# A change to a kernel

A Trainium2 kernel in raw Bass. Each change is traced through the code before it is run; then its result is given, and at the end why.

## The inputs

From the reference program:

~~~python
kernel_name = 'mk_conv_seq_d2_conv_nchw512_r4_d43c47'
~~~

The reference program's inputs, by name, type and shape:

~~~text
x: float32 [2, 128, 56, 56]
L0_conv_w_qs: float32 [128, 128]
L0_conv_b_qs: float32 [128]
L0_conv_w_vs: float32 [128, 128]
L0_conv_b_vs: float32 [128]
L0_conv_mix_w: float32 [2, 16]
L0_conv_w_out: float32 [128, 128]
L0_conv_bn_gamma: float32 [128]
L0_conv_bn_beta: float32 [128]
L1_conv_gamma: float32 [1, 128, 1, 1]
L1_conv_w_qkv: float32 [384, 128]
L1_conv_w_out: float32 [128, 128]
L1_conv_cpb_w0: float32 [32, 2]
L1_conv_cpb_b0: float32 [32]
L1_conv_cpb_w1: float32 [32, 32]
L1_conv_cpb_b1: float32 [32]
L1_conv_cpb_w2: float32 [8, 32]
L1_conv_cpb_b2: float32 [8]
~~~

## The kernel

This version passes the check below. Parts that the changes do not touch are left out, as marked.

~~~python
import numpy as np
import concourse.bass as bass
from concourse import mybir
from contextlib import ExitStack
F32, F16, BF16 = mybir.dt.float32, mybir.dt.float16, mybir.dt.bfloat16
ALU, ACT, AX = mybir.AluOpType, mybir.ActivationFunctionType, mybir.AxisListType
NB, C, H, W = 2, 128, 56, 56
N = H * W
HP = H // 2
NP = HP * HP
QB = 8 * W
ROWS8 = H // 8
QT = 2 * W
TILES = QB // QT
QT0 = 128
HD = 16
D = 2 * H - 1
DR = D + 1
TROWS = 4
TC = TROWS * D
ROUNDS = DR // (4 * TROWS)
BROWS = H + 7
MROWS = H + 6
SPLIT = 31
HALF = NP // 2
INV_BN = float(np.float32(1.0) / np.sqrt(np.float32(1.0 + 1e-5)))
LN_EPS = 1e-5
MAXROW = 48
QW, KW, VW, OW, BV, BQ, BK, WG = 0, 256, 512, 576, 704, 768, 770, 772
C_ID, C_SEL, C_FLIP, C_ONE, C_QM, C_KM, C_MEAN, C_EPS, CW = 0, 128, 132, 188, 189, 191, 193, 321, 322
# ... lines 31 to 41 stand in the diff
    def __init__(self, i):
        self.i = i
        self.biased = i >= FIRST1
        groups = GROUPS1 if self.biased else GROUPS0
        k = i - FIRST1 if self.biased else i
        self.group = i // ROWS8
        self.b, self.g, self.u = k // (groups * ROWS8), k // ROWS8 % groups, k % ROWS8
        self.tiles = 28 if self.biased else 7
        self.keys = 128 if self.biased else QT
        if self.biased:
            self.work = [(p, t, c) for p in range(2) for t in range(TILES) for c in range(7)]
            return
# ... lines 54 to 60 stand in the diff
BASE = [0]
for unit in UNITS:
# ... lines 63 to 68 stand in the diff
        self.jobs = {(s, w): [] for s in range(-PRE, LAST + POST) for w in "ab"}
        self.deal_pairs()
        self.place_jobs()
        self.number()
    def start(self, i):
        return BASE[i] if i >= 0 else -7
    def window(self, unit):
        first, end = self.start(unit.i - 1) - 1, BASE[unit.i] - 1
        if not unit.biased and 0 < unit.u < ROWS8 - 1:
            return (first, end - 1) if unit.u % 2 else (first - 1, end)
# ... lines 79 to 107 stand in the diff
                at = BASE[first.i - 3]
                put(at, "b", "k", group, 0, 0)
                put(at + 2, "b", "k", group, 1, 0)
                put(at + 4, "b", "v", group, 0)
# ... lines 112 to 116 left out
        for b in range(NB):
            first = FIRST1 + b * GROUPS1 * ROWS8
            steps = range(BASE[first - 6], BASE[first - 4])
            for n in range(7):
                at = steps[2 * n * len(steps) // 14]
                put(at, "b", "m", b, n)
                put(at + 1, "b", "w", b, n)
    def number(self):
        self.ring, self.nth = {}, {}
# ... lines 126 to 133 stand in the diff
    def add(self, job, count):
        self.ring[job] = len(self.order)
        kind = "stack" if job[0] in "qk" else job[0]
        self.nth[job] = count.get(kind, 0)
        count[kind] = self.nth[job] + 1
        self.order.append(job)
    def last(self, kind, match):
        return max(self.nth[j] + 1 for j in self.order if j[0] in kind and match(j))
PLAN = Plan()
def bank_of(job):
    return RING0 + PLAN.ring[job] % RING
def build(nc, x, small, mixes, consts, wg0, wg1, out):
    ctx = ExitStack()
    with ctx:
        def sb(name, shape, dt=F32):
            return ctx.enter_context(nc.sbuf_tensor(name, shape, dt))
        def sem(name):
            return ctx.enter_context(nc.semaphore(name))
        src = [sb(f"src{b}", [C, N]) for b in range(NB)]
        xacc = sb("xacc", [C, NB * N])
        cst = sb("cst", [128, CW])
        sml = sb("sml", [128, SW])
        bar = sb("bar", [128, BW])
        pi = sb("pi", [128, 8])
        wg = [sb(f"wg{k}", [128, WG]) for k in range(2)]
# ... lines 159 to 170 stand in the diff
        maxes0 = sb("maxes0", [QT0, 2, 4, 4, 2])
        maxes1 = sb("maxes1", [QT, 2, TILES, 2, 7])
        negmax0 = sb("negmax0", [QT0, 2, 4, 128], F16)
        negmax1 = sb("negmax1", [QT, 2, TILES, 128], F16)
        sums = [sb(f"sums{k}", [128, QB]) for k in range(2)]
# ... lines 176 to 182 stand in the diff
        mstage = sb("mstage", [128, 2, 2, MROWS * W], BF16)
        P = ctx.enter_context(nc.psum_tensor("P", [128, 8, 512], F32))
        early = mstage[:, :, :, :].rearrange("p a s n -> p (a s n)").bitcast(F32)
        pooled = [early[:, 0:NP], early[:, 4100:4100 + NP]]
        mix = early[:, 800:800 + 1024]
# ... lines 188 to 193 stand in the diff
        lots = flat[:, 3 * ROUNDS * TC:3 * ROUNDS * TC + 10 * 448].bitcast(F32).rearrange("p (a n) -> p a n", n=448)
        keys0 = [keys[1][:, 0, k * NP:(k + 1) * NP] for k in range(2)]
        vals0 = [vals[1][:, 7 * k:7 * k + 7, :, :] for k in range(2)]
        t_hi = nc.dram_tensor("t_hi", (8, DR * D), F16)
        t_lo = nc.dram_tensor("t_lo", (8, DR * D), F16)
        t_bf = nc.dram_tensor("t_bf", (8, DR * D), BF16)
        g_bias = nc.dram_tensor("g_bias", (8, QT, D * W), F16)
        g_max = nc.dram_tensor("g_max", (8, QT, (D - 1) * W), BF16)
        d_den = nc.dram_tensor("d_den", (4, QB), F32)
        d_rden = nc.dram_tensor("d_rden", (4, QB), F32)
        small_loaded, mix_loaded, x_loaded = sem("small_loaded"), sem("mix_loaded"), [sem("x_loaded0"), sem("x_loaded1")]
        wg_loaded, wg_ready, wout_ready = [sem("wg_loaded0"), sem("wg_loaded1")], sem("wg_ready"), sem("wout_ready")
        blank, marks_loaded = sem("blank"), sem("marks_loaded")
        cleared, xacc_made = sem("cleared"), sem("xacc_made")
        pool_steps, pooled_made = [sem("pool_steps0"), sem("pool_steps1")], sem("pooled_made")
        pos_made, pos_steps, logs_made = sem("pos_made"), sem("pos_steps"), sem("logs_made")
        net_mm, net_act, net_dve = sem("net_mm"), sem("net_act"), sem("net_dve")
# ... lines 211 to 217 stand in the diff
        scores_made, max_done, neg_made = sem("scores_made"), sem("max_done"), [sem("neg_made0"), sem("neg_made1")]
        neg_turned, shifted = sem("neg_turned"), sem("shifted")
        st_made, exp_done, pv_done = sem("st_made"), sem("exp_done"), sem("pv_done")
        sums_made, den_out, den_in, rden_made, rden_out, rden_in = (sem(n) for n in (
            "sums_made", "den_out", "den_in", "rden_made", "rden_out", "rden_in"))
        scaled_made, yproj, added = sem("scaled_made"), sem("yproj"), sem("added")
        upper_in, upper_free, lower_in, lower_free = (
            sem("upper_in"), sem("upper_free"), sem("lower_in"), sem("lower_free"))
        mbias_in = [sem("mbias_in0"), sem("mbias_in1")]
        out_stored = sem("out_stored")
# ... lines 228 to 234 stand in the diff
            if job[0] == "q":
                unit = UNITS[job[1]]
                return src[unit.b][:, unit.u * QB:(unit.u + 1) * QB], job[2], QB
            first = UNITS[job[1] * ROWS8]
            if first.biased:
                return src[first.b][:, job[2] * QB:(job[2] + 1) * QB], job[3], QB
            return pooled[first.b][:, job[2] * HALF:(job[2] + 1) * HALF], 0, HALF
        def group_of(job):
            return UNITS[job[1]].group if job[0] in "qso" else job[1]
        def is_biased(group):
            return group >= NB * GROUPS0
# ... lines 246 to 248 left out
        def load_group(eng, group):
            k = group % 2
            if is_biased(group):
                eng.dma_start(wg[k][:, :], wg1[(group - NB * GROUPS0) % GROUPS1]).then_inc(wg_loaded[k], 16)
                return
            packed = wg0[group % GROUPS0]
            eng.dma_start(wg[k][:, :], packed).then_inc(wg_loaded[k], 16)
            for s in range(4):
                p, r = s // 2, s % 2
                eng.dma_start(quarter[k][32 * s:32 * s + 24, :], packed[64 * r:64 * r + 24, BQ + p:BK + p + 1])\
                    .then_inc(wg_loaded[k], 16)
# ... lines 260 to 330 left out
        def _(pool):
# ... lines 332 to 341 left out
            G.memset(vals0[0], 1.0)
            G.memset(vals0[1], 1.0).then_inc(cleared, 1)
            def scale_weights(group):
                k = group % 2
# ... lines 346 to 386 stand in the diff
                own = pool_steps[1]
                pool.wait_ge(x_loaded[b], 16)
                pool.wait_ge(pooled_made, 1)
                G.tensor_tensor(tall, img[:, :, 0::2], img[:, :, 1::2], ALU.add).then_inc(own, 1)
                pool.wait_ge(own, 1)
                G.tensor_tensor(tall[:, :, 1:HP], tall[:, :, 1:HP], img[:, :, 1:W - 2:2], ALU.add).then_inc(own, 1)
# ... lines 393 to 397 left out
                G.tensor_scalar(pooled[b], pooled[b], 1.0 / 9.0, None, ALU.mult).then_inc(own, 1)
                pool.wait_ge(own, 5)
                G.tensor_scalar(px[:, 0, :], px[:, 0, :], 1.5, None, ALU.mult).then_inc(own, 1)
                pool.wait_ge(own, 6)
                G.tensor_scalar(px[:, :, 0], px[:, :, 0], 1.5, None, ALU.mult).then_inc(pooled_made, 1)
# ... lines 403 to 437 stand in the diff
            def free(job):
                n = PLAN.ring[job] - RING
                if n < 0:
                    return
                last = PLAN.order[n]
                count = PLAN.nth[last] + 1
# ... lines 444 to 450 stand in the diff
                    pe.wait_ge(shifted, count)
                elif last[0] == "o":
                    pe.wait_ge(added, count)
                elif last[0] == "n":
                    pe.wait_ge(net_act, count)
                elif last[0] == "m":
                    pe.wait_ge(ln_cent, count)
                elif last[0] == "w":
                    pe.wait_ge(ln_own, count)
                elif last[1] == 0:
# ... lines 461 to 488 stand in the diff
                if n >= 2:
                    pe.wait_ge(exp_done, n - 1)
                if kt == 0:
                    pe.wait_ge(shifted, 1 + PLAN.nth["s", unit.i, p if unit.biased else 0])
                for r in range(2):
                    if unit.biased:
                        rows = slice(64 * r, 64 * r + 49)
                        mm(P[:, 2 * p + r, 0:QB], keys[unit.group % 2][rows, p, kt * 128:(kt + 1) * 128],
                           q_two[unit.i % 2][rows, p, :], start=True, stop=False, skip_group_check=True)
                    else:
                        rows = slice(32 * (2 * p + r), 32 * (2 * p + r) + 25)
                        last = mm(P[0:QT, 2 * p + r, 0:QB], keys0[unit.group % 2][rows, kt * QT:(kt + 1) * QT],
                                  q_two[unit.i % 2][rows, 0, :], start=True, stop=True, skip_group_check=True)
                if not unit.biased:
                    last.then_inc(st_made, 1)
            def biases(s, p):
                unit, kt = STEPS[s]
                nth = unit.i - FIRST1 + 1
                if kt == 0 and p == 0:
                    pe.wait_ge(upper_in, 16 * nth)
                if H - 2 - 2 * kt in (SPLIT - 1, SPLIT - 2) and p == 0:
                    pe.wait_ge(lower_in, 16 * nth)
                for r in range(2):
                    for e in range(2):
                        at = (H - 1 - 2 * kt - e) * W
                        last = mm(P[64 * e:64 * e + W, 2 * p + r, 0:QB], flip[:, :],
                                  bstage[0:QT, 2 * p + r, at:at + QB], start=False, stop=True, skip_group_check=True)
                last.then_inc(st_made, 1)
# ... lines 517 to 569 left out
            def turn_maxima(job):
# ... lines 571 to 581 left out
                else:
# ... lines 583 to 585 left out
                    for t in range(unit.wide):
                        size, at = unit.queries(t), unit.tile0 + t * QT0
                        width = min(size, QB - at)
                        last = mm(P[:, bank, at:at + width], negmax0[0:size, i % 2, t, :], eye16[0:size, 0:width],
                                  start=False, stop=True, skip_group_check=True)
                last.then_inc(neg_turned, 1)
            def project_out(job):
                _, j = job
                unit = UNITS[j]
                if not unit.biased:
# ... lines 596 to 602 stand in the diff
                r, depth = NET[n]
                o = P[:, bank_of(job), 0:TC]
                if depth:
                    pe.wait_ge(net_dve, NET_HIDDEN.index((r, depth - 1)) + 1)
# ... lines 607 to 609 left out
                else:
# ... lines 611 to 613 left out
                    rows = posq[:, 4 * r:4 * r + 4].unsqueeze(2).broadcast_to([128, TROWS, D])
# ... lines 615 to 643 left out
            def beside(s, w):
                for job in PLAN.jobs[s, w]:
                    if job[0] in "qk":
                        project(job)
                    elif job[0] == "v":
                        project_values(job)
                    elif job[0] == "s":
                        turn_maxima(job)
                    elif job[0] == "o":
                        project_out(job)
                    elif job[0] == "n":
                        network(job)
                    elif job[0] == "x":
                        mixture(job)
                    else:
                        moment(job)
# ... lines 660 to 679 stand in the diff
        def _(act):
            A = nc.scalar.activation
            act.wait_ge(small_loaded, 32)
            def residual(b):
                act.wait_ge(x_loaded[b], 16)
                A(xacc[:, b * N:(b + 1) * N], src[b][:, :], ACT.Identity, bias=sml[:, S_BETA:S_BETA + 1]).then_inc(xacc_made, 1)
            act.wait_ge(pos_steps, 1)
            A(pos[:, 2, :], pos[:, 1, :], ACT.Ln, bias=1.0).then_inc(logs_made, 1)
            def exponentials(s, p):
                unit, kt = STEPS[s]
                kr = unit.keys
                act.wait_ge(st_made, 2 * s + p + 1)
# ... lines 692 to 711 stand in the diff
                A(q_two[i % 2][:, p, :], P[:, bank_of(job), 0:QB], ACT.Copy).then_inc(shifted, 1)
            def network(job):
                n = job[1]
# ... lines 715 to 730 left out
            def moment(job):
# ... lines 732 to 738 left out
                else:
                    act.wait_ge(ln_var, nth + 1)
                    if nth:
                        act.wait_ge(ln_done, nth)
                    A(lnt[:, 1, :], P[:, bank_of(job), 0:QB], ACT.Ln, bias=cst[:, C_EPS:C_EPS + 1]).then_inc(ln_own, 1)
                    act.wait_ge(ln_own, nth + 1)
                    A(lnt[:, 1, :], lnt[:, 1, :], ACT.Exp, scale=-0.5).then_inc(ln_inv, 1)
# ... lines 746 to 752 stand in the diff
                        network(job)
                    elif job[0] == "x":
                        mixture(job)
                    elif job[0] in "mw":
                        moment(job)
# ... lines 758 to 771 left out
        def _(dve):
            V = nc.vector
            def pool_source(b):
# ... lines 775 to 784 left out
                V.tensor_tensor(px[:, 1:HP, :], px[:, 1:HP, :], tall[:, 1:H - 2:2, :], ALU.add).then_inc(own, 1)
                dve.wait_ge(own, 4)
                V.tensor_scalar(pooled[b], pooled[b], 1.0 / 9.0, None, ALU.mult).then_inc(own, 1)
                dve.wait_ge(own, 5)
# ... lines 789 to 852 stand in the diff
                    else:
                        mixture_end()
            def place_values(job):
                _, group, m = job
# ... lines 857 to 860 left out
                for e in range(2 if biased else 1):
                    size = W if biased else QT
                    rows = slice(64 * e, 64 * e + size)
# ... lines 864 to 915 left out
            def centre(job):
                _, b, n = job
# ... lines 918 to 920 left out
            def normed(job):
                _, b, n = job
                cols = slice(n * QB, (n + 1) * QB)
                dve.wait_ge(ln_inv, ROWS8 * b + n + 1)
                V.scalar_tensor_tensor(out=src[b][:, cols], in0=src[b][:, cols], scalar=sml[:, S_GLN:S_GLN + 1],
# ... lines 926 to 933 stand in the diff
                    elif job[0] == "o":
                        add_up(job)
                    elif job[0] == "m":
                        centre(job)
                    elif job == ("x", 1):
                        mixture_begin(job)
                        waiting.append(job)
# ... lines 941 to 948 left out
            dve.wait_ge(pos_made, 1)
            V.scalar_tensor_tensor(out=pos[:, 1, :], in0=pos[:, 0, :], scalar=-1.0, in1=pos[:, 0, :],
                                   op0=ALU.mult, op1=ALU.max).then_inc(pos_steps, 1)
# ... lines 952 to 960 stand in the diff
                        dve.wait_ge(x_loaded[b], 16)
                        V.tensor_reduce(out=bar[:, B_SUM + b:B_SUM + b + 1], in_=src[b][:, :], op=ALU.add, axis=AX.X)\
                            .then_inc(sums_of_x, 1)
                if s == -2:
                    dve.wait_ge(logs_made, 1)
                    dve.wait_ge(pos_steps, 2)
                    V.tensor_tensor(pos[:, 4, :], pos[:, 2, :], pos[:, 3, :], ALU.mult).then_inc(pos_steps, 1)
                    dve.wait_ge(pos_steps, 3)
                    for j in range(4):
                        q = slice(32 * j, 32 * j + 32)
# ... lines 971 to 980 stand in the diff
    from concourse import mybir as _mybir
    from concourse.bass_utils import run_bass_kernel_spmd as _run
    a = {k: _np.asarray(v) for k, v in inputs.items()}
    f = _np.float32
    def pack(wq, bq, wk, bk, wv, bv, wo, groups, heads_of, width, part_of):
        blocks = 48 // width if width == 16 else 4
        w = _np.zeros((groups, 128, WG), f)
        for g in range(groups):
            for s in range(4):
                h, part, p, r = heads_of(g, s), part_of(s), s // 2, s % 2
                rows = slice(h * 16 + part * width, h * 16 + part * width + width)
# ... lines 992 to 1049 left out
    args = [nc.dram_tensor(n, v.shape, _mybir.dt.from_np(v.dtype), kind="ExternalInput").ap() for n, v in arrays.items()]
    args.append(nc.dram_tensor("out_0", (NB, C, N), _mybir.dt.float32, kind="ExternalOutput").ap())
# ... lines 1052 to 1054 left out
~~~

## The check

Each version is built for the chip and then run in the instruction-level simulator with its race detector on. The run must end, and the outputs must be finite and agree with the reference within bounds. A version can fail by a data race, a semaphore race, a deadlock, NaN or inf, wrong values, a read of memory that it has not written, or a refusal by the build. The simulator fills memory that was never written with NaN and refuses most reads of bytes that still belong to an earlier tile.

## Change 1, to the kernel above

~~~diff
--- before.py
+++ after.py
@@ -31,11 +31,11 @@
 S_W0Y, S_W0X, S_W1, S_W2, S_B0, S_B1, S_B2, S_WQ, S_BQ, S_GBN, S_BETA, S_GLN, SW = (
     0, 128, 256, 384, 512, 513, 514, 515, 643, 644, 645, 646, 647)
 B_SUM, B_MEAN, B_LOG, B_TOP, B_EXP, B_DEN, B_GBN, BW = 0, 2, 4, 20, 28, 44, 52, 53
-A_Q, A_K, A_QM, A_KM, AW = 0, 2, 4, 6, 8
+A_Q, A_K, AW = 0, 2, 4
 NET = [(step - depth, depth) for step in range(ROUNDS + 2) for depth in (2, 1, 0) if 0 <= step - depth < ROUNDS]
 NET_HIDDEN = [layer for layer in NET if layer[1] < 2]
 RING, RING0, PV = 3, 4, 7
-PRE, POST = 14, 16
+PRE, POST = 14, 14
 GROUPS0, GROUPS1 = 4, 2
 FIRST1 = NB * GROUPS0 * ROWS8
 class Unit:
@@ -54,7 +54,7 @@
         self.wide = 3 + (self.u + 1) % 2
         self.tile0 = QT0 // 2 * (self.u % 2)
         self.slot = 2 * ((4 * self.group + self.u // 2) % 2) + self.u % 2
-        self.work = [(p, t, c) for t in range(self.wide) for c in range(2) for p in (1, 0)]
+        self.work = [(t, c) for t in range(self.wide) for c in range(2)]
     def queries(self, t):
         return QT0 // 2 if self.u == ROWS8 - 1 and t == 3 else QT0
 UNITS = [Unit(i) for i in range(FIRST1 + NB * GROUPS1 * ROWS8)]
@@ -63,6 +63,7 @@
     BASE.append(BASE[-1] + unit.tiles)
 STEPS = [(unit, kt) for unit in UNITS for kt in range(unit.tiles)]
 LAST = len(STEPS)
+HALVES = (2, 3, 0, 1)
 class Plan:
     def __init__(self):
         self.pairs = {(s, w): [] for s in range(-PRE, LAST + POST) for w in "ab"}
@@ -79,29 +80,29 @@
         return first - (not unit.biased and unit.u > 0), end
     def deal_pairs(self):
         for unit in UNITS:
-            places = [(s, w) for s in range(*self.window(unit)) for w in "ab"]
+            places = [(s, w) for s in range(*self.window(unit)) for w in ("ab" if unit.biased else "a")]
             for k, what in enumerate(unit.work):
-                self.pairs[places[k * len(places) // len(unit.work)]].append((unit, k, *what))
+                self.pairs[places[k * len(places) // len(unit.work)]].append((unit, k, what))
     def place_jobs(self):
         put = lambda s, w, *job: self.jobs[s, w].append(job)
         for n in range(2):
-            put(-12, "ab"[n], "k", 0, n, 0)
-        put(-11, "a", "v", 0, 0)
+            put(-13 + n, "b", "k", 0, n, 0)
+        put(-11, "b", "v", 0, 0)
         for unit in UNITS:
             i = unit.i
-            at = self.start(i - 1) - (3 if unit.biased else 6 if unit.u % 2 else 4)
+            at = self.start(i - 1) - (4 if unit.biased else 6) + (i == 0)
             for p in range(2 if unit.biased else 1):
                 put(at, "b", "q", i, p)
             if unit.biased:
                 put(BASE[i] - 10 if i > FIRST1 else BASE[i] - 1, "a", "s", i, 0)
                 put(BASE[i] - 1, "a", "s", i, 1)
             else:
-                put(BASE[i] - 1, "a", "s", i, 0)
-            put(BASE[i + 1] + (8 if i >= FIRST1 else 7), "b", "o", i)
+                put(BASE[i] - 1, "b", "s", i, 0)
+            put(BASE[i + 1] + (10 if i >= FIRST1 else 9), "b", "o", i)
         for n in range(len(NET)):
             put(n, "b", "n", n)
-        put(2, "a", "x", 0)
-        put(4, "a", "x", 1)
+        put(2, "b", "x", 0)
+        put(4, "b", "x", 1)
         for group in range(1, len(UNITS) // ROWS8):
             first = UNITS[group * ROWS8]
             if not first.biased:
@@ -126,8 +127,8 @@
         self.order, count = [], {}
         for s in range(-PRE, LAST + POST):
             for w in "ab":
-                for unit, k, p, t, c in self.pairs[s, w]:
-                    for r in range(2):
+                for unit, k, what in self.pairs[s, w]:
+                    for r in range(2 if unit.biased else 4):
                         self.add(("c", unit.i, k, r), count)
                 for job in self.jobs[s, w]:
                     self.add(job, count)
@@ -159,12 +160,12 @@
         biases = [sb(f"biases{k}", [128, AW]) for k in range(2)]
         quarter = [sb(f"quarter{k}", [128, 3]) for k in range(2)]
         marks = sb("marks", [128, 4])
-        narrow = [sb(f"narrow{k}", [128, 2, 4, 32]) for k in range(2)]
         keys = [sb(f"keys{k}", [128, 2, 28 * 128], F16) for k in range(2)]
         vals = [sb(f"vals{k}", [128, 28, 4, HD + 1]) for k in range(2)]
         q_stack = sb("q_stack", [128, 4, QB], F16)
         q_two = [sb(f"q_two{k}", [128, 2, QB], F16) for k in range(2)]
-        high = sb("high", [128, 2, QB], F16)
+        projected = sb("projected", [128, 2, QB])
+        high = sb("high", [128, QB], F16)
         eye16 = sb("eye16", [128, 128], F16)
         probs = sb("probs", [128, 3, 4, QB])
         junk = sb("junk", [QT, 4, QB], BF16)
@@ -176,7 +177,6 @@
         den = sb("den", [QT, 4, TILES])
         rden = sb("rden", [QT, 4, TILES])
         rwide = sb("rwide", [128, QB])
-        scaled = sb("scaled", [128, QB])
         flip = sb("flip", [QT, W], F16)
         lnt = sb("lnt", [128, 2, QB])
         bstage = sb("bstage", [128, 4, BROWS * W], F16)
@@ -188,6 +188,7 @@
         pos = early[:, 1824:1824 + 5 * DR].rearrange("p (a n) -> p a n", n=DR)
         tall = early[:, 2400:2400 + H * HP].rearrange("p (y x) -> p y x", x=HP)
         posq = early[:, 4000:4000 + 4 * ROUNDS]
+        narrow = [early[:, 5000 + 256 * k:5256 + 256 * k].rearrange("p (a s j) -> p a s j", a=2, j=32) for k in range(2)]
         flat = bstage[:, :, :].rearrange("p s n -> p (s n)")
         tab_hi, tab_lo = flat[:, 0:ROUNDS * TC], flat[:, ROUNDS * TC:2 * ROUNDS * TC]
         tab_bf = flat[:, 2 * ROUNDS * TC:3 * ROUNDS * TC].bitcast(BF16)
@@ -211,7 +212,7 @@
         table_made, table_stored, spread = sem("table_made"), sem("table_stored"), sem("spread")
         sums_of_x, pi_mm, pi_act, pi_dve, pi_made = (
             sem("sums_of_x"), sem("pi_mm"), sem("pi_act"), sem("pi_dve"), sem("pi_made"))
-        proj_made, high_made, stacked = sem("proj_made"), sem("high_made"), sem("stacked")
+        proj_made, copied, high_made, stacked = (sem(n) for n in ("proj_made", "copied", "high_made", "stacked"))
         vproj, vals_made = sem("vproj"), sem("vals_made")
         ln_mean, ln_cent, ln_sq, ln_var, ln_own, ln_inv, ln_done = (sem(n) for n in (
             "ln_mean", "ln_cent", "ln_sq", "ln_var", "ln_own", "ln_inv", "ln_done"))
@@ -228,7 +229,7 @@
         ident = eye16[0:QT, 0:QT]
         q_flat = q_stack[:, :, :].rearrange("k a n -> k (a n)")
         mean = cst[:, C_MEAN:C_MEAN + 128]
-        IDLE0 = PLAN.last("k", lambda j: j[1] < NB * GROUPS0)
+        IDLE0 = PLAN.last("qk", lambda j: j[1] < (FIRST1 if j[0] == "q" else NB * GROUPS0))
         def key_columns(group, p, n, rows):
             return keys[group % 2][rows, p, n * 512:(n + 1) * 512].rearrange("k (a c) -> k a c", c=64)[:, :, 0:W]
         def stack_source(job):
@@ -346,41 +347,73 @@
                 pool.wait_ge(wg_loaded[k], loads(group))
                 if is_biased(group):
                     qb, kb, n = wg[k][:, BQ:BQ + 2], wg[k][:, BK:BK + 2], 2
-                    qm, km, one = (cst[:, c:c + 1] for c in (C_QM + 1, C_KM + 1, C_ONE))
+                    one = cst[:, C_ONE:C_ONE + 1]
                     G.tensor_scalar(wg[k][:, KW:KW + 256], wg[k][:, KW:KW + 256], HD ** -0.5, None, ALU.mult)
                 else:
                     qb, kb, n = quarter[k][:, 0:1], quarter[k][:, 2:3], 1
-                    qm, km, one = (marks[:, c:c + 1] for c in (0, 2, 3))
+                    one = marks[:, 3:4]
                     blocks = wg[k][:, QW:QW + 512].rearrange("c (s j) -> c s j", j=64)
                     G.tensor_scalar(narrow[k][:, 0, :, 0:24], blocks[:, 0:4, 0:24], 1.0, None, ALU.mult)
                     G.tensor_scalar(narrow[k][:, 1, :, 0:24], blocks[:, 4:8, 0:24], HD ** -0.5, None, ALU.mult)
                 G.tensor_scalar(biases[k][:, A_Q:A_Q + n], qb, 1.0, None, ALU.mult)
-                G.tensor_scalar(biases[k][:, A_K:A_K + n], kb, HD ** -0.5, one, ALU.mult, ALU.add)
-                G.tensor_scalar(biases[k][:, A_QM:A_QM + n], qb, qm, None, ALU.mult)
-                G.tensor_scalar(biases[k][:, A_KM:A_KM + n], kb, HD ** -0.5, km, ALU.mult, ALU.mult).then_inc(wg_ready, 1)
+                G.tensor_scalar(biases[k][:, A_K:A_K + n], kb, HD ** -0.5, one, ALU.mult, ALU.add).then_inc(wg_ready, 1)
             def weigh_output(group):
                 first = UNITS[group * ROWS8]
                 k, at = group % 2, 2 * first.g + first.b
                 pool.wait_ge(pi_made, 1)
                 G.tensor_scalar(wg[k][:, OW:OW + 128], wg[k][:, OW:OW + 128], pi[:, at:at + 1], None, ALU.mult)\
                     .then_inc(wout_ready, 1)
-            def normalise(j):
-                pool.wait_ge(sums_made, j + 1)
-                pool.dma_start(d_den[:, :], sums[j % 2][HD:128:32, :]).then_inc(den_out, 16)
-                pool.wait_ge(den_out, 16 * (j + 1))
-                pool.dma_start(den[:, :, :], d_den[:, :].rearrange("s (p a) -> p s a", a=TILES)).then_inc(den_in, 16)
-                pool.wait_ge(rden_made, j + 1)
-                pool.dma_start(d_rden[:, :].rearrange("s (p a) -> p s a", a=TILES), rden[:, :, :]).then_inc(rden_out, 16)
-                pool.wait_ge(rden_out, 16 * (j + 1))
-                if j:
-                    pool.wait_ge(scaled_made, j)
-                for s in range(4):
-                    pool.dma_start(rwide[32 * s:32 * s + 32, :], d_rden[s:s + 1, :].broadcast_to([32, QB]))\
-                        .then_inc(rden_in, 16)
-                pool.wait_ge(rden_in, 64 * (j + 1))
-                if j:
-                    pool.wait_ge(yproj, j)
-                G.tensor_tensor(scaled[:, :], sums[j % 2][:, :], rwide[:, :], ALU.mult).then_inc(scaled_made, 1)
+            def normalise(s):
+                if s - 1 in BASE[1:]:
+                    j = BASE.index(s - 1) - 1
+                    pool.wait_ge(sums_made, j + 1)
+                    pool.dma_start(d_den[:, :], sums[j % 2][HD:128:32, :]).then_inc(den_out, 16)
+                if s - 2 in BASE[1:]:
+                    j = BASE.index(s - 2) - 1
+                    pool.wait_ge(den_out, 16 * (j + 1))
+                    pool.dma_start(den[:, :, :], d_den[:, :].rearrange("s (p a) -> p s a", a=TILES)).then_inc(den_in, 16)
+                if s - 5 in BASE[1:]:
+                    j = BASE.index(s - 5) - 1
+                    pool.wait_ge(rden_made, j + 1)
+                    pool.dma_start(d_rden[:, :].rearrange("s (p a) -> p s a", a=TILES), rden[:, :, :]).then_inc(rden_out, 16)
+                if s - 6 in BASE[1:]:
+                    j = BASE.index(s - 6) - 1
+                    pool.wait_ge(rden_out, 16 * (j + 1))
+                    if j:
+                        pool.wait_ge(yproj, j)
+                    pool.dma_start(rwide[:, :], d_rden[:, :].unsqueeze(1).broadcast_to([4, 32, QB])).then_inc(rden_in, 16)
+                if s - 8 in BASE[1:]:
+                    j = BASE.index(s - 8) - 1
+                    pool.wait_ge(rden_in, 16 * (j + 1))
+                    G.tensor_tensor(rwide[:, :], sums[j % 2][:, :], rwide[:, :], ALU.mult).then_inc(scaled_made, 1)
+            def stack(job):
+                _, p, width = stack_source(job)
+                group, n = group_of(job), PLAN.nth[job]
+                k, c = group % 2, "qk".index(job[0])
+                mask = cst[:, (C_QM, C_KM)[c] + 1:(C_QM, C_KM)[c] + 2] if is_biased(group) else marks[:, 2 * c:2 * c + 1]
+                f, h = projected[:, n % 2, 0:width], high[:, 0:width]
+                pool.wait_ge(copied, n + 1)
+                if n:
+                    pool.wait_ge(stacked, n)
+                G.tensor_scalar(h, f, mask, None, ALU.mult).then_inc(high_made, 1)
+                if job[0] == "q":
+                    unit = UNITS[job[1]]
+                    o = q_stack[:, 2 * (unit.i % 2) + p if unit.biased else unit.slot, :]
+                elif is_biased(group):
+                    pool.wait_ge(cleared, 3 if k == 0 else 5)
+                    o = key_columns(group, p, job[2], slice(0, 128))
+                    f, h = (a.rearrange("k (a c) -> k a c", c=W) for a in (f, h))
+                else:
+                    o = keys0[k][:, job[2] * HALF:(job[2] + 1) * HALF]
+                pool.wait_ge(high_made, n + 1)
+                G.tensor_tensor(o, f, h, ALU.add).then_inc(stacked, 1)
+            def clear_second(k):
+                G.memset(keys[k][:, :, :], 0.0)
+                G.memset(vals[k][:, :, :, :], 0.0).then_inc(cleared, 1)
+                pool.wait_ge(cleared, 2 + 2 * k)
+                G.memset(vals[k][0:W, :, :, HD:HD + 1], 1.0)
+                G.memset(vals[k][64:64 + W, :, :, HD:HD + 1], 1.0).then_inc(cleared, 1)
+                pool.wait_ge(cleared, 3 + 2 * k)
             def pool_source(b):
                 img = src[b][:, :].rearrange("c (y x) -> c y x", x=W)
                 px = pooled[b].rearrange("c (y x) -> c y x", x=HP)
@@ -403,35 +436,30 @@
             pool.wait_ge(small_loaded, 32)
             pool.wait_ge(marks_loaded, 8 * 16)
             scale_weights(0)
-            scale_weights(1)
-            G.memset(keys[0][:, :, :], 0.0)
-            G.memset(vals[0][:, :, :, :], 0.0).then_inc(cleared, 1)
-            pool.wait_ge(cleared, 2)
-            G.memset(vals[0][0:W, :, :, HD:HD + 1], 1.0)
-            G.memset(vals[0][64:64 + W, :, :, HD:HD + 1], 1.0).then_inc(cleared, 1)
-            pool.wait_ge(cleared, 3)
-            weigh_output(0)
-            weigh_output(1)
-            for unit in UNITS:
-                i = unit.i
-                if i:
-                    normalise(i - 1)
-                if i == 8:
+            for s in range(-PRE, LAST + POST):
+                normalise(s)
+                for w in "ab":
+                    for job in PLAN.jobs[s - 1, w] if s > -PRE else []:
+                        if job[0] in "qk":
+                            stack(job)
+                if s == -1:
+                    scale_weights(1)
+                if s == 5:
+                    clear_second(0)
+                if s == 10:
+                    weigh_output(0)
+                    weigh_output(1)
+                if s == BASE[8]:
                     pool_source(1)
-                if i == FIRST1 + 1:
-                    G.memset(keys[1][:, :, :], 0.0)
-                    G.memset(vals[1][:, :, :, :], 0.0).then_inc(cleared, 1)
-                    pool.wait_ge(cleared, 4)
-                    G.memset(vals[1][0:W, :, :, HD:HD + 1], 1.0)
-                    G.memset(vals[1][64:64 + W, :, :, HD:HD + 1], 1.0).then_inc(cleared, 1)
-                    pool.wait_ge(cleared, 5)
-                if unit.u == 1 and 1 <= unit.group < len(UNITS) // ROWS8 - 1:
-                    pool.wait_ge(yproj, unit.group * ROWS8)
-                    load_group(pool, unit.group + 1)
-                    scale_weights(unit.group + 1)
-                    if unit.group + 1 < NB * GROUPS0:
-                        weigh_output(unit.group + 1)
-            normalise(len(UNITS) - 1)
+                if s == BASE[FIRST1 + 1] + 9:
+                    clear_second(1)
+                for group in range(2, len(UNITS) // ROWS8):
+                    if s == BASE[(group - 1) * ROWS8 + 1] + 3:
+                        pool.wait_ge(yproj, (group - 1) * ROWS8)
+                        load_group(pool, group)
+                        scale_weights(group)
+                        if not is_biased(group):
+                            weigh_output(group)
         @block.tensor
         def _(pe):
             mm = nc.tensor.matmul
@@ -444,7 +472,7 @@
                 if last[0] == "c":
                     pe.wait_ge(max_done, count)
                 elif last[0] in "qk":
-                    pe.wait_ge(stacked, count)
+                    pe.wait_ge(copied, count)
                 elif last[0] == "v":
                     pe.wait_ge(vals_made, count)
                 elif last[0] == "s":
@@ -461,28 +489,32 @@
                     pe.wait_ge(pi_act, 1)
                 else:
                     pe.wait_ge(pi_dve, 1)
-            def first_pass(unit, k, p, t, c):
+            def stacks_ready(unit, k):
                 if k == 0:
-                    group = unit.group
                     pe.wait_ge(stacked, 1 + max(PLAN.nth["q", unit.i, int(unit.biased)],
-                                                PLAN.last("k", lambda j: j[1] == group) - 1))
-                elif not unit.biased and (p, t, c) == (1, 3, 0) and unit.u < ROWS8 - 1:
+                                                PLAN.last("k", lambda j: j[1] == unit.group) - 1))
+                elif not unit.biased and unit.u < ROWS8 - 1 and k == 6:
                     pe.wait_ge(stacked, 1 + PLAN.nth["q", unit.i + 1, 0])
+            def first_pass0(unit, k, what, r):
+                t, c = what
+                if r == 0:
+                    stacks_ready(unit, k)
+                job, h = ("c", unit.i, k, r), HALVES[r]
+                free(job)
+                rows = slice(32 * h, 32 * h + 24)
+                at, size = unit.slot * QB + unit.tile0 + t * QT0, unit.queries(t)
+                mm(P[0:size, bank_of(job), 0:HALF], q_flat[rows, at:at + size],
+                   keys0[unit.group % 2][rows, c * HALF:(c + 1) * HALF], start=True, stop=True).then_inc(scores_made, 1)
+            def first_pass1(unit, k, what):
+                p, t, c = what
+                stacks_ready(unit, k)
                 for r in range(2):
                     job = ("c", unit.i, k, r)
                     free(job)
-                    if unit.biased:
-                        o = P[0:QT, bank_of(job), 0:QB]
-                        rows = slice(64 * r, 64 * r + 48)
-                        mm(o.rearrange("q (a n) -> q a n", n=W), q_stack[rows, 2 * (unit.i % 2) + p, t * QT:(t + 1) * QT],
-                           key_columns(unit.group, p, c, rows), start=True, stop=True).then_inc(scores_made, 1)
-                    else:
-                        h = 2 * p + r
-                        rows = slice(32 * h, 32 * h + 24)
-                        at, size = unit.slot * QB + unit.tile0 + t * QT0, unit.queries(t)
-                        mm(P[0:size, bank_of(job), 0:HALF], q_flat[rows, at:at + size],
-                           keys0[unit.group % 2][rows, c * HALF:(c + 1) * HALF], start=True, stop=True)\
-                            .then_inc(scores_made, 1)
+                    o = P[0:QT, bank_of(job), 0:QB]
+                    rows = slice(64 * r, 64 * r + 48)
+                    mm(o.rearrange("q (a n) -> q a n", n=W), q_stack[rows, 2 * (unit.i % 2) + p, t * QT:(t + 1) * QT],
+                       key_columns(unit.group, p, c, rows), start=True, stop=True).then_inc(scores_made, 1)
             def scores(s, p):
                 unit, kt = STEPS[s]
                 n = 2 * s + p
@@ -596,7 +628,7 @@
                     pe.wait_ge(wout_ready, unit.group + 1)
                 pe.wait_ge(scaled_made, j + 1)
                 free(job)
-                mm(P[:, bank_of(job), 0:QB], wg[unit.group % 2][:, OW:OW + 128], scaled[:, :], start=True, stop=True)\
+                mm(P[:, bank_of(job), 0:QB], wg[unit.group % 2][:, OW:OW + 128], rwide[:, :], start=True, stop=True)\
                     .then_inc(yproj, 1)
             def network(job):
                 n = job[1]
@@ -660,20 +692,39 @@
             pe.wait_ge(small_loaded, 32)
             pe.wait_ge(cleared, 1)
             for s in range(-PRE, LAST + POST):
-                inside = 0 <= s < LAST
-                biased = inside and STEPS[s][0].biased
-                for p, w in enumerate("ab"):
-                    if biased:
+                if 0 <= s < LAST and STEPS[s][0].biased:
+                    for p, w in enumerate("ab"):
                         for pair in PLAN.pairs[s, w]:
-                            first_pass(*pair)
+                            first_pass1(*pair)
+                        scores(s, p)
+                        biases(s, p)
+                        beside(s, w)
+                else:
+                    inside, groups = 0 <= s < LAST, [g for w in "ab" for g in PLAN.pairs[s, w]]
+                    for g in groups[:1]:
+                        if g[0].biased:
+                            first_pass1(*g)
+                        else:
+                            first_pass0(*g, 0)
                     if inside:
-                        scores(s, p)
-                    if biased:
-                        biases(s, p)
-                    else:
-                        for pair in PLAN.pairs[s, w]:
-                            first_pass(*pair)
-                    beside(s, w)
+                        scores(s, 0)
+                    for g in groups[:1]:
+                        if not g[0].biased:
+                            first_pass0(*g, 1)
+                            first_pass0(*g, 2)
+                    if inside:
+                        scores(s, 1)
+                    for g in groups[:1]:
+                        if not g[0].biased:
+                            first_pass0(*g, 3)
+                    for g in groups[1:]:
+                        if g[0].biased:
+                            first_pass1(*g)
+                        else:
+                            for r in range(4):
+                                first_pass0(*g, r)
+                    beside(s, "a")
+                    beside(s, "b")
                 if 1 <= s <= LAST:
                     values(s - 1)
         @block.scalar
@@ -692,20 +743,15 @@
                 if p == 0 and s >= 3:
                     act.wait_ge(pv_done, s - 2)
                 A(probs[0:kr, s % 3, 2 * p:2 * p + 2, :], P[0:kr, 2 * p:2 * p + 2, 0:QB], ACT.Exp).then_inc(exp_done, 1)
-            def high_part(job):
+            def take_projection(job):
                 _, p, width = stack_source(job)
-                group, n = group_of(job), PLAN.nth[job]
-                k, c = group % 2, "qk".index(job[0])
+                k, n = group_of(job) % 2, PLAN.nth[job]
+                at = (A_Q, A_K)["qk".index(job[0])] + p
                 act.wait_ge(proj_made, n + 1)
                 if n >= 2:
                     act.wait_ge(stacked, n - 1)
-                bias = biases[k][:, (A_QM, A_KM)[c] + p:(A_QM, A_KM)[c] + p + 1]
-                if is_biased(group):
-                    mask = cst[:, (C_QM, C_KM)[c] + 1:(C_QM, C_KM)[c] + 2]
-                else:
-                    mask = marks[:, 2 * c:2 * c + 1]
-                A(high[:, n % 2, 0:width], P[:, bank_of(job), 0:width], ACT.Identity, bias=bias, scale=mask)\
-                    .then_inc(high_made, 1)
+                A(projected[:, n % 2, 0:width], P[:, bank_of(job), 0:width], ACT.Identity, bias=biases[k][:, at:at + 1])\
+                    .then_inc(copied, 1)
             def shift(job):
                 _, i, p = job
                 act.wait_ge(neg_turned, PLAN.nth[job] + 1)
@@ -746,7 +792,7 @@
             def beside(s, w):
                 for job in PLAN.jobs[s, w]:
                     if job[0] in "qk":
-                        high_part(job)
+                        take_projection(job)
                     elif job[0] == "s":
                         shift(job)
                     elif job[0] == "n":
@@ -789,64 +835,45 @@
                 V.tensor_scalar(px[:, 0, :], px[:, 0, :], 1.5, None, ALU.mult).then_inc(own, 1)
                 dve.wait_ge(own, 6)
                 V.tensor_scalar(px[:, :, 0], px[:, :, 0], 1.5, None, ALU.mult).then_inc(pooled_made, 1)
-            def first_pass(unit, k, p, t, c):
-                if unit.biased and (t, c) == (0, 0):
+            def first_pass0(unit, k, what):
+                t, c = what
+                size, n = unit.queries(t), unit.wide
+                for r in range(4):
+                    job = ("c", unit.i, k, r)
+                    settle(PLAN.ring[job] - RING)
+                    dve.wait_ge(scores_made, PLAN.nth[job] + 1)
+                    V.tensor_reduce(out=maxes0[0:size, unit.i % 2, t, HALVES[r], c:c + 1],
+                                    in_=P[0:size, bank_of(job), 0:HALF], op=ALU.max, axis=AX.X).then_inc(max_done, 1)
+                if k + 1 == len(unit.work):
+                    dve.wait_ge(max_done, PLAN.nth["c", unit.i, k, 3] + 1)
+                    if unit.i:
+                        dve.wait_ge(neg_turned, PLAN.nth["s", unit.i - 1, 0] + 1)
+                    V.tensor_reduce(out=negmax0[:, unit.i % 2, 0:n, 24::32], in_=maxes0[:, unit.i % 2, 0:n, :, :],
+                                    op=ALU.max, axis=AX.X, negate=True).then_inc(neg_made[0], 1)
+            def first_pass1(unit, k, what):
+                p, t, c = what
+                if (t, c) == (0, 0):
                     dve.wait_ge(mbias_in[p], 16 * (unit.i - FIRST1 + 1))
                 for r in range(2):
                     job = ("c", unit.i, k, r)
-                    settle_stacks(PLAN.ring[job] - RING)
+                    settle(PLAN.ring[job] - RING)
                     dve.wait_ge(scores_made, PLAN.nth[job] + 1)
-                    if unit.biased:
-                        end = (2 * t + H - 1 - 8 * c) * W + W - 1
-                        bias = mstage[0:QT, p, r, end:end - QB:-1] if end >= QB else mstage[0:QT, p, r, end::-1]
-                        V.tensor_tensor_reduce(out=junk[:, PLAN.nth[job] % 4, :], in0=P[0:QT, bank_of(job), 0:QB], in1=bias, scale=1.0,
-                                               scalar=-3.0e38, op0=ALU.add, op1=ALU.max,
-                                               accum_out=maxes1[:, p, t, r, c:c + 1]).then_inc(max_done, 1)
-                    else:
-                        size = unit.queries(t)
-                        V.tensor_reduce(out=maxes0[0:size, unit.i % 2, t, 2 * p + r, c:c + 1],
-                                        in_=P[0:size, bank_of(job), 0:HALF], op=ALU.max, axis=AX.X).then_inc(max_done, 1)
-                if unit.biased and k + 1 in (len(unit.work) // 2, len(unit.work)):
+                    end = (2 * t + H - 1 - 8 * c) * W + W - 1
+                    bias = mstage[0:QT, p, r, end:end - QB:-1] if end >= QB else mstage[0:QT, p, r, end::-1]
+                    V.tensor_tensor_reduce(out=junk[:, PLAN.nth[job] % 4, :], in0=P[0:QT, bank_of(job), 0:QB], in1=bias,
+                                           scale=1.0, scalar=-3.0e38, op0=ALU.add, op1=ALU.max,
+                                           accum_out=maxes1[:, p, t, r, c:c + 1]).then_inc(max_done, 1)
+                if k + 1 in (len(unit.work) // 2, len(unit.work)):
                     dve.wait_ge(max_done, PLAN.nth["c", unit.i, k, 1] + 1)
                     if unit.i > FIRST1:
                         dve.wait_ge(neg_turned, PLAN.nth["s", unit.i - 1, p] + 1)
                     V.tensor_reduce(out=negmax1[:, p, :, 48::64], in_=maxes1[:, p, :, :, :], op=ALU.max, axis=AX.X,
                                     negate=True).then_inc(neg_made[p], 1)
-                elif not unit.biased and k + 1 == len(unit.work):
-                    dve.wait_ge(max_done, PLAN.nth["c", unit.i, k, 1] + 1)
-                    if unit.i:
-                        dve.wait_ge(neg_turned, PLAN.nth["s", unit.i - 1, 0] + 1)
-                    n = unit.wide
-                    V.tensor_reduce(out=negmax0[:, unit.i % 2, 0:n, 24::32], in_=maxes0[:, unit.i % 2, 0:n, :, :],
-                                    op=ALU.max, axis=AX.X, negate=True).then_inc(neg_made[0], 1)
-            def stack(job):
-                _, p, width = stack_source(job)
-                group, n = group_of(job), PLAN.nth[job]
-                k = group % 2
-                bank = P[:, bank_of(job), 0:width]
-                rest = high[:, n % 2, 0:width]
-                dve.wait_ge(high_made, n + 1)
-                if job[0] == "q":
-                    unit = UNITS[job[1]]
-                    slot = 2 * (unit.i % 2) + p if unit.biased else unit.slot
-                    o, bias = q_stack[:, slot, :], biases[k][:, A_Q + p:A_Q + p + 1]
-                else:
-                    bias = biases[k][:, A_K + p:A_K + p + 1]
-                    if is_biased(group):
-                        dve.wait_ge(cleared, 3 if k == 0 else 5)
-                        o = key_columns(group, p, job[2], slice(0, 128))
-                        bank, rest = (a.rearrange("k (a c) -> k a c", c=W) for a in (bank, rest))
-                    else:
-                        o = keys0[k][:, job[2] * HALF:(job[2] + 1) * HALF]
-                V.scalar_tensor_tensor(out=o, in0=bank, scalar=bias, in1=rest, op0=ALU.add, op1=ALU.add)\
-                    .then_inc(stacked, 1)
             waiting = []
-            def settle_stacks(n):
+            def settle(n):
                 while waiting and PLAN.ring[waiting[0]] <= n:
                     job = waiting.pop(0)
-                    if job[0] in "qk":
-                        stack(job)
-                    elif job[0] == "w":
+                    if job[0] == "w":
                         normed(job)
                     elif job[0] == "n":
                         network(job)
@@ -926,8 +953,8 @@
                                        in1=lnt[:, 1, :], op0=ALU.mult, op1=ALU.mult).then_inc(ln_done, 1)
             def beside(s, w):
                 for job in PLAN.jobs[s, w]:
-                    settle_stacks(PLAN.ring[job] - RING)
-                    if job[0] in "qkwn":
+                    settle(PLAN.ring[job] - RING)
+                    if job[0] in "wn":
                         waiting.append(job)
                     elif job[0] == "v":
                         place_values(job)
@@ -952,9 +979,9 @@
             V.tensor_scalar(pos[:, 3, :], pos[:, 0, :], 1.0, -1.0, ALU.min, ALU.max).then_inc(pos_steps, 1)
             for s in range(-PRE, LAST + POST):
                 for w in "ab":
-                    for pair in PLAN.pairs[s, w]:
-                        first_pass(*pair)
-                    settle_stacks(len(PLAN.order))
+                    for group in PLAN.pairs[s, w]:
+                        (first_pass1 if group[0].biased else first_pass0)(*group)
+                    settle(len(PLAN.order))
                     beside(s, w)
                 if s == 0:
                     for b in range(NB):
@@ -971,10 +998,10 @@
                         last = V.tensor_copy(posq[q, :].rearrange("p (r a) -> p r a", a=TROWS),
                                              pos[q, 4, :].rearrange("p (r b a) -> p r b a", b=4, a=TROWS)[:, :, j, :])
                     last.then_inc(pos_steps, 1)
-                for j in (j for j in range(len(UNITS)) if s == BASE[j + 1] + 3):
+                for j in (j for j in range(len(UNITS)) if s == BASE[j + 1] + 4):
                     dve.wait_ge(den_in, 16 * (j + 1))
                     V.reciprocal(rden[:, :, :], den[:, :, :]).then_inc(rden_made, 1)
-            settle_stacks(len(PLAN.order))
+            settle(len(PLAN.order))
 def kernel(**inputs):
     import numpy as _np
     import concourse.bacc as _bacc
~~~

### Trace

1. Hunks in order.
   - Constants: `biases` shrinks from 8 to 4 columns, and POST goes from 16 to 14.
   - Unbiased `work` becomes `(t, c)`, with four heads per item (`HALVES`).
   - `deal_pairs` uses place "a" only for unbiased units. Jobs k, q, v, s, o and x move places.
   - `number` counts 4 or 2 ring entries per item.
   - Buffers: `narrow` becomes a view of `mstage`, `projected` is new, `high` loses a half, and `scaled` is dropped in favour of `rwide`.
   - New semaphore `copied`. IDLE0 now covers q as well.
   - Pool gains a step loop with `normalise(s)`, `stack` and `clear_second`.
   - PE: `free` waits on `copied` for q and k. First passes are split. The step loop has a biased branch and another branch.
   - ACT: `take_projection`. DVE: `first_pass0/1`, `settle`, and the reciprocal at +4.

2. Does the new `narrow` overlap its neighbours in `early`? ROWS8 = 56//8 = 7, DR = 112, ROUNDS = 7. In fp32 columns: pooled[0] 0..783, mix 800..1823, pos 1824..2383, tall 2400..3967, posq 4000..4027, pooled[1] 4100..4883, narrow 5000..5511. The view has 2·2·62·56/2 = 6944 columns. The ranges are disjoint. The later bias load into `mstage` uses IDLE0 in lines left out. IDLE0 now includes q jobs below FIRST1, which are the last readers of `narrow`.

3. Projection path for stack job n. ACT waits `proj_made` n+1 and, for n ≥ 2, `stacked` n-1, so the last reader of `projected[:, n % 2]` (job n-2) is finished. Pool waits `copied` n+1 and `stacked` n before it writes the single `high`, then `high_made` n+1 before the add. All operands are in SBUF, as GpSimd requires: the Trainium skill's PSUM page says GpSimd cannot touch PSUM, and the bank is now read by ACT only. PE frees the bank on `copied`, incremented by that read.

4. `normalise`: could `rwide` be overwritten while PE reads it? The DMA at BASE[j+1]+6 follows `pool.wait_ge(yproj, j)`, which covers unit j-1. The multiply follows `rden_in` 16·(j+1), a single DMA per unit. The write to `den` for the next unit comes after `rden_made` of this one. The last "o" sits at LAST+10, inside POST = 14. The source `[4, 32, QB]` against `rwide[:, :]` `[128, QB]` differs in shape with equal element counts; the printed lines do not show whether the builder accepts that.

5. `cleared`: 1 from `vals0[1]`, then `clear_second(0)` gives 2 and 3, and `clear_second(1)` gives 4 and 5. FIRST1 = 2·4·7 = 56, so the second clear is at BASE[57]+9, after Pool has waited `sums_made` 57; the last reads of `keys0` and `vals0` (unit 55) precede that. Group 9's key placement is left out, so its order against this clear stays unread.

6. Unbiased windows. u = 0 has 7 steps for 8 items, so two items share its first step; odd u has 6 for 6; other even u has 8 for 8. Unit 0 runs from step -8; its k jobs are at -13 and -12 and its q at -12, stacked by Pool one step later. For k = 6 at BASE[i]-3, q of unit i+1 is at BASE[i]-6 and stacked at BASE[i]-5. These close: `groups[1:]` issues in ring order, since unbiased items are all in "a".

7. Does PE issue order equal ring order in every step? `number` goes `for w in "ab"`: pairs of w, then jobs of w. So ring order is pairs a, jobs a, pairs b, jobs b. The biased branch on PE keeps that. The other branch collects `groups = [g for w in "ab" for g in PLAN.pairs[s, w]]`, issues all of them, then `beside(s, "a")` and `beside(s, "b")`. The two differ when a step outside the biased branch has both jobs in "a" and pairs in "b".

8. Which step could that be? Unit 57 is biased: window = (BASE[56]-1, BASE[57]-1), 28 steps times 2 places = 56 places. Its work is 2·4·7 = 56 items (TILES = 448/112 = 4), one per place. So step BASE[56]-1 has (57, k=0) in "a" and (57, k=1) in "b". That step belongs to unit 55, `STEPS[s][0].biased` false, so PE takes the second branch. Jobs in "a" there: for i = FIRST1 the line `put(BASE[i] - 10 if i > FIRST1 else BASE[i] - 1, "a", "s", i, 0)` gives s(56,0), and the next line gives s(56,1). Both precede pair b in the ring.

9. Ring numbers with RING = 3. c(57,0,0) = n, c(57,0,1) = n+1, s(56,0) = n+2, s(56,1) = n+3, c(57,1,0) = n+4, c(57,1,1) = n+5. PE issues n and n+1, then n+4 in `groups[1:]`. `free` for n+4 looks at n+1 and waits `max_done`, which DVE can supply. `free` for n+5 looks at `PLAN.order[n + 2]` = s(56,0), so it runs `pe.wait_ge(shifted, count)` with that job's count.

10. Can `shifted` reach it? ACT's `shift` starts with `act.wait_ge(neg_turned, PLAN.nth[job] + 1)`. `neg_turned` for s(56,0) is incremented by `turn_maxima`, called only from `beside(s, "a")`, which PE reaches after the blocked wait. PE is one in-order stream, so it waits on its own later instruction. Could further "a" jobs from unseen lines break the pattern? They would add entries between n+1 and the pair in "b", making its waits land on unissued jobs as well.

11. Do other steps share this? Unit 56's pairs fill BASE[55]-1 to BASE[56]-2, four to a place. The printed placements put no "a" job there: q, o, k, v, m, w, x and n go to "b". From BASE[56] on, the biased branch keeps ring order. The fault is therefore at the one boundary step.

12. Weighing: the circular wait at step BASE[56]-1 follows from printed lines on every schedule. The DMA shape in step 4 and the unseen placements are only possible troubles, and no unordered access was found before the boundary. The forecast is that PE will stop there, with ACT, DVE and Pool starving behind it.

Verdict before the run: it deadlocks (chance of passing: 4 in 100).

### Result

The version deadlocked.

~~~text
DeadlockException: Deadlock detected!
simulate(): machine quiescent with 22 timeline(s) still parked — deadlock:
  core 0 I-11695: parked on SemWait { wait: SyncWait { sync_type: semaphore, id: 147, ant_name: Some("shifted"), wait_mode: sem_ge_imm, wait_value: Some(57), wait_reg: None }, receive_overhead_ns: 29 }
  core 0 I-124: parked on SemWait { wait: SyncWait { sync_type: semaphore, id: 144, ant_name: Some("neg_made0"), wait_mode: sem_ge_imm, wait_value: Some(58), wait_reg: None }, receive_overhead_ns: 0 }
  core 0 I-1572: parked on SemWait { wait: SyncWait { sync_type: semaphore, id: 151, ant_name: Some("sums_made"), wait_mode: sem_ge_imm, wait_value: Some(56), wait_reg: None }, receive_overhead_ns: 8 }
  core 0 I-36556: parked on SemWait { wait: SyncWait { sync_type: semaphore, id: 146, ant_name: Some("neg_turned"), wait_mode: sem_ge_imm, wait_value: Some(57), wait_reg: None }, receive_overhead_ns: 8 }
  core 0 I-45031: parked on SemWait { wait: SyncWait { sync_type: semaphore, id: 142, ant_name: Some("scores_made"), wait_mode: sem_ge_imm, wait_value: Some(1716), wait_reg: None }, receive_overhead_ns: 7 }
[cut]
~~~

## Trying a fix

Steps 7 to 10 found it: PE waits for `shifted` 57, which is s(56,0), while ACT waits for `neg_turned` 57. DVE's 1716 is c(57,1,1): 1600 + 112 + 4. The repair must issue "a" jobs before "b" pairs, as `number` counts them.

~~~diff
--- before.py
+++ after.py
@@ -701,5 +701,5 @@
                         beside(s, w)
                 else:
-                    inside, groups = 0 <= s < LAST, [g for w in "ab" for g in PLAN.pairs[s, w]]
+                    inside, groups = 0 <= s < LAST, PLAN.pairs[s, "a"]
                     for g in groups[:1]:
                         if g[0].biased:
@@ -725,4 +725,6 @@
                                 first_pass0(*g, r)
                     beside(s, "a")
+                    for g in PLAN.pairs[s, "b"]:
+                        first_pass1(*g)
                     beside(s, "b")
                 if 1 <= s <= LAST:
~~~

PE now follows the ring in the second branch too, so both "s" jobs of unit 56 precede c(57,1,0). Every pair in "b" is biased, because `deal_pairs` gives unbiased units only "a", so `first_pass1` fits. No counts or space change. The remaining risk is the biased part, which the first run did not complete: group 9's left-out key placement must follow `clear_second(1)` at BASE[57]+9. Its likely later place makes a pass probable. Chance of passing: 82 in 100.

The patched version passed the check.

The run confirms that issuing in ring order ends the deadlock and that nothing after it fails; it was not run on a chip. The patch cures the fault. It gives up only the issue of "b" pairs ahead of "a" jobs outside biased steps, which by the printed placements changes PE's order at step BASE[56]-1 alone. The forecast's place for group 9's keys was a guess at left-out lines. `number` could instead count both places' pairs first there.

## Why change 1 failed

The deciding rule is in the code: one PE stream follows the order in which the code issues it, so its wait for a bank must never rest on a job that the same stream issues later. Before the change, PE walked each `w` in turn, and issue order matched ring order. The Trainium skill gives each engine its own instruction stream synchronised by semaphores, so a chip would hang as well; not run.

The trace in hindsight. Steps 7 to 10 decided it, and they hold. The doubt in step 4 over the `rwide` shape is settled: the program was built, and the patched version passed. Step 5's key placement for group 9 still rests on left-out lines, but the patched version ran past that clear with no error.

To carry over. When a change regroups the issue loop of one engine over a shared ring of banks, compare its order with the order in which the ring was numbered, above all at the step where one kind of unit hands over to another.
